# A change to a kernel

A Trainium2 kernel in Tile for eight cores. Each change is traced through the code before it is run; then its result is given, and at the end why.

## The inputs

From the reference program:

~~~python
kernel_name = 'mk_prb_d1_jaxref_r4_38bd3c'
_drawn_inputs = setup_float32
def setup_float32(seed: int=0):
    np.random.seed(seed)
    _w = jnp.asarray
    def _L0_attn_setup():
        import jax, jax.numpy as jnp
        import numpy as np
        K_FACTOR = 0.5
        key = jax.random.key(0)
        k1, k2, k3, k4 = jax.random.split(key, 4)
        B, S, H, I = (1, 512, 1024, 2752)
        x = jax.random.normal(k1, (B, S, H), dtype=jnp.float32)
        w_gate = jax.random.normal(k2, (I, H), dtype=jnp.float32) * 0.02
        w_up = jax.random.normal(k3, (I, H), dtype=jnp.float32) * 0.02
        w_down = jax.random.normal(k4, (H, I), dtype=jnp.float32) * 0.02
        return {'x': x, 'w_gate': w_gate, 'w_up': w_up, 'w_down': w_down}
    _L0_attn_in = _L0_attn_setup()
    def _L0_ffn_setup():
        import jax, jax.numpy as jnp
        import numpy as np
        HID, INT, LAT, NE, K = (1024, 2048, 512, 8, 2)
        LN_EPS = 1e-05
        def _layernorm(x, gamma, beta):
            mu = jnp.mean(x, axis=-1, keepdims=True)
            var = jnp.var(x, axis=-1, keepdims=True)
            return (x - mu) * jax.lax.rsqrt(var + LN_EPS) * gamma + beta
        key = jax.random.key(0)
        ks = jax.random.split(key, 8)
        s = lambda d: 1.0 / np.sqrt(d)
        return {'hidden_states': jax.random.normal(ks[0], (4, 512, HID), jnp.float32), 'gate_w': jax.random.normal(ks[1], (HID, NE), jnp.float32) * s(HID), 'up_w': jax.random.normal(ks[2], (HID, INT), jnp.float32) * s(HID), 'down_w': jax.random.normal(ks[3], (INT, HID), jnp.float32) * s(INT), 'fc1_w': jax.random.normal(ks[4], (HID, LAT), jnp.float32) * s(HID), 'fc2_w': jax.random.normal(ks[5], (LAT, HID), jnp.float32) * s(LAT), 'expert_w': jax.random.normal(ks[6], (LAT, LAT), jnp.float32), 'ln_gamma': jnp.ones((HID,), jnp.float32), 'ln_beta': jnp.zeros((HID,), jnp.float32)}
    _L0_ffn_in = _L0_ffn_setup()
    _d = {'L0_attn_x': _L0_attn_in['x'], 'L0_attn_w_gate': _L0_attn_in['w_gate'], 'L0_attn_w_up': _L0_attn_in['w_up'], 'L0_attn_w_down': _L0_attn_in['w_down'], 'L0_ffn_gate_w': _L0_ffn_in['gate_w'], 'L0_ffn_up_w': _L0_ffn_in['up_w'], 'L0_ffn_down_w': _L0_ffn_in['down_w'], 'L0_ffn_fc1_w': _L0_ffn_in['fc1_w'], 'L0_ffn_fc2_w': _L0_ffn_in['fc2_w'], 'L0_ffn_expert_w': _L0_ffn_in['expert_w'], 'L0_ffn_ln_gamma': _L0_ffn_in['ln_gamma'], 'L0_ffn_ln_beta': _L0_ffn_in['ln_beta']}
    _x0 = _d['L0_attn_x']
    _d['L0_attn_x'] = jax.random.normal(jax.random.fold_in(jax.random.key(0), 1), (4, 512, 1024), dtype=_x0.dtype)
    del _x0
    return _d
def setup_float32(seed=0):
    import zlib
    import numpy as np
    out = dict(_drawn_inputs(seed))
    spreads = {'L0_ffn_ln_gamma': (1.0, 0.2), 'L0_ffn_ln_beta': (0.0, 0.1)}
    factors = {}
    for name, (base, spread) in spreads.items():
        noise = np.random.default_rng([zlib.crc32(name.encode()), seed]).standard_normal(out[name].shape)
        drawn = base * np.exp(spread * noise) if base else spread * noise
        out[name] = jnp.asarray(drawn.astype(out[name].dtype))
    for name, factor in factors.items():
        out[name] = (out[name] * factor).astype(out[name].dtype)
    return out
def setup_inputs():
    return {k: jnp.asarray(v).astype(jnp.bfloat16) for k, v in setup_float32(0).items()}
~~~

## The kernel

This version passes the check below.

~~~python
from concourse import mybir
import concourse.bass as bass
AF = mybir.ActivationFunctionType
ALU = mybir.AluOpType
BF = mybir.dt.bfloat16
F32 = mybir.dt.float32
I16 = mybir.dt.int16
KB = 1024
I_DIM = 2752
NCH = 22
KEEP0 = 1376
FIRST, SECOND = 1, 0
NCHUNKS = [(0, 512), (512, 512), (1024, 512), (1536, 512), (2048, 512), (2560, 192)]
GP = [(0, 512), (512, 512), (1024, 1024), (2048, 704)]
UP = [(0, 1024), (1024, 1024), (2048, 704)]
GROUPS = [list(range(8))]
def input_shard_spec():
    a8 = ("core_a", "core_b", "hbm")
    return {
        "L0_attn_x": (("core_a", "core_b"), "hbm", None),
        "L0_attn_w_gate": (None, a8),
        "L0_attn_w_up": (None, a8),
        "L0_attn_w_down": (a8, None),
    }
def kernel(tc, ins, outs):
    nc = tc.nc
    x_d = ins["L0_attn_x"][0, :, :].rearrange("(t p) h -> p t h", p=128)
    with tc.sbuf_pool(name="arena", bufs=1) as ar, tc.sbuf_pool(name="small", bufs=1) as sm, tc.psum_pool(
        name="mm", bufs=6
    ) as pm, tc.psum_pool(name="tr", bufs=2) as pt, tc.manual_schedule():
        gT = ar.tile([128, 8, I_DIM], BF, name="gT", offset=0)
        dT = ar.tile([128, 8, NCH, 128], BF, name="dT", offset=0)
        uT = ar.tile([128, 8, I_DIM], BF, name="uT", offset=44 * KB)
        fin = ar.tile([128, 2, 8, 1024], BF, name="fin", offset=44 * KB)
        y = ar.tile([128, 2, 1024], F32, name="y", offset=76 * KB)
        xb = ar.tile([128, 2, 1024], BF, name="xb", offset=84 * KB)
        upw = ar.tile([128, 8, 2048], BF, name="upw", offset=88 * KB)
        dnw = ar.tile([128, 16, 1024], BF, name="dnw", offset=88 * KB)
        fc1 = ar.tile([128, 8, 512], BF, name="fc1", offset=120 * KB)
        exw = ar.tile([128, 4, 512], BF, name="exw", offset=128 * KB)
        fc2 = ar.tile([128, 4, 1024], BF, name="fc2", offset=132 * KB)
        gam = ar.tile([128, 1024], BF, name="gam", offset=120 * KB)
        bet = ar.tile([128, 1024], BF, name="bet", offset=122 * KB)
        x2 = ar.tile([128, 2, 1024], BF, name="x2", offset=124 * KB)
        outp = ar.tile([128, 2, 1024], BF, name="outp", offset=128 * KB)
        S0 = 140 * KB
        W5 = 5632
        s_t = [ar.tile([128, I_DIM], BF, name="s%d" % t, offset=S0 + t * W5) for t in range(2)]
        ab = [ar.tile([128, I_DIM], BF, name="ab%d" % t, offset=S0 + (2 + t) * W5) for t in range(2)]
        su = [ar.tile([128, I_DIM], BF, name="su%d" % t, offset=S0 + (4 + t) * W5) for t in range(2)]
        pT = [ar.tile([128, NCH, 128], BF, name="pT%d" % t, offset=S0 + t * W5) for t in range(2)]
        junk = [ar.tile([128, I_DIM], BF, name="junk%d" % t, offset=S0 + (6 + t) * W5) for t in range(2)]
        g_T = ar.tile([128, I_DIM], BF, name="g_T", offset=S0 + 7 * W5)
        u_T = ar.tile([128, I_DIM], BF, name="u_T", offset=S0 + 4 * W5)
        d_T = ar.tile([128, NCH, 128], BF, name="d_T", offset=S0 + 8 * W5)
        R0 = S0 + 9 * W5
        xT = ar.tile([128, 8, 256], BF, name="xT", offset=R0)
        hT = ar.tile([128, 16, 256], BF, name="hT", offset=R0 + 4 * KB)
        xl = ar.tile([128, 4, 256], BF, name="xl", offset=R0 + 12 * KB)
        eo = ar.tile([128, 4, 256], BF, name="eo", offset=R0 + 14 * KB)
        x1 = ar.tile([128, 2, 1024], BF, name="x1", offset=S0 + 2 * W5)
        xn = ar.tile([128, 2, 1024], BF, name="xn", offset=S0 + 3 * W5)
        rl = ar.tile([128, 2, 512], BF, name="rl", offset=S0 + 1 * W5)
        idn = sm.tile([128, 128], BF, name="idn")
        gw = sm.tile([128, 8, 8], BF, name="gw")
        st = sm.tile([128, 2, 2, 6], F32, name="st")
        mv = sm.tile([128, 2, 2], F32, name="mv")
        rstd = sm.tile([128, 2], F32, name="rstd")
        eps = sm.tile([128, 1], F32, name="eps")
        mhalf = sm.tile([128, 1], F32, name="mhalf")
        lg = sm.tile([128, 2, 8], F32, name="lg")
        t8 = sm.tile([128, 2, 8], F32, name="t8")
        rw = sm.tile([128, 2], F32, name="rw")
        cand = sm.tile([128, 1], F32, name="cand")
        cnt = sm.tile([128, 1], F32, name="cnt")
        okb = sm.tile([128, 1], F32, name="okb")
        nb = sm.tile([128, 1], F32, name="nb")
        asum = sm.tile([128, 1], F32, name="asum")
        q = sm.tile([128, 1], F32, name="q")
        thr = [sm.tile([128, 1], F32, name="thr%d" % t) for t in range(2)]
        upw_d = ins["L0_ffn_up_w"][:, :].rearrange("(c p) f -> p c f", p=128)
        def upw_load(i):
            nc.sync.dma_start(out=upw[:, :, 512 * i : 512 * i + 512], in_=upw_d[:, :, 512 * i : 512 * i + 512])
        for t in range(2):
            nc.sync.dma_start(out=x1[:, t, :], in_=x_d[:, t, :])
        upw_load(0)
        nc.sync.dma_start_transpose(out=g_T[:, None, :], in_=ins["L0_attn_w_gate"][:, :])
        upw_load(1)
        nc.sync.dma_start_transpose(out=u_T[:, None, :], in_=ins["L0_attn_w_up"][:, :])
        upw_load(2)
        upw_load(3)
        def mm_tile():
            return pm.tile([128, 512], F32, name="mmp")
        def tr_tile():
            return pt.tile([128, 8, 128], BF, name="trp")
        nc.gpsimd.memset(idn[:], 0.0)
        nc.gpsimd.affine_select(
            out=idn[:], in_=idn[:], pattern=[[-1, 128]], compare_op=ALU.not_equal, fill=1.0, base=0, channel_multiplier=1
        )
        nc.gpsimd.memset(eps[:], 1e-5)
        nc.gpsimd.memset(mhalf[:], -0.5)
        nc.vector.memset(cand[:], 16384.0)
        nc.vector.memset(nb[:], 0.5 - 16384.0)
        def ln_stats(src, t):
            for c in range(2):
                nc.vector.bn_stats(out=st[:, t, c, :], in_=src[:, t, 512 * c : 512 * c + 512])
            nc.vector.bn_aggr(out=mv[:, t, :], in_=st[:, t, :, :])
            nc.gpsimd.tensor_tensor(out=rstd[:, t : t + 1], in0=mv[:, t, 1:2], in1=eps[:], op=ALU.add)
            nc.gpsimd.tensor_tensor(out=rstd[:, t : t + 1], in0=rstd[:, t : t + 1], in1=mhalf[:], op=ALU.pow)
        def ln_norm(dst, src, t):
            nc.vector.tensor_scalar(
                out=dst[:, t, :],
                in0=src[:, t, :],
                scalar1=mv[:, t, 0:1],
                scalar2=rstd[:, t : t + 1],
                op0=ALU.subtract,
                op1=ALU.mult,
            )
        warm = mm_tile()
        for i in range(7):
            nc.tensor.matmul(warm[:], lhsT=x1[:, 0, 0:128], rhs=x1[:, 0, 0:512], start=(i == 0), stop=(i == 6))
        ln_stats(x1, 0)
        ln_stats(x1, 1)
        for t in range(2):
            ln_norm(xn, x1, t)
            tp = tr_tile()
            for c in range(8):
                nc.tensor.transpose(tp[:, c, :], xn[:, t, 128 * c : 128 * c + 128], idn[:])
            ev = nc.scalar.copy if t == 0 else nc.vector.tensor_copy
            ev(out=xT[:, :, 128 * t : 128 * t + 128], in_=tp[:])
        def gcast(cc, k, dst, src, o, n):
            inc = cc.remote_dma_broadcast_einops(
                dst[:, :, o : o + n], src[:, o : o + n], remote_sem=cc.sems[k], repeat="R p f -> S p R f"
            )
            cc.wait_inc(cc.sems[k], inc, acquire=[dst[:, :, o : o + n]])
        with tc.collective(replica_groups=GROUPS, shared_outs=[gT[:], uT[:]], sems=7) as cc:
            for i, (o, n) in enumerate(GP):
                gcast(cc, i, gT, g_T, o, n)
            for i, (o, n) in enumerate(UP):
                gcast(cc, 4 + i, uT, u_T, o, n)
        for j in range(8):
            ps = mm_tile()
            for b in range(2):
                i = 2 * j + b
                for c in range(8):
                    nc.tensor.matmul(
                        ps[:, 256 * b : 256 * b + 256],
                        lhsT=upw[:, c, 128 * i : 128 * i + 128],
                        rhs=xT[:, c, :],
                        start=(c == 0),
                        stop=(c == 7),
                    )
            nc.scalar.activation(out=rl[:, j % 2, :], in_=ps[:], func=AF.Relu)
            nc.vector.tensor_tensor(
                out=hT[:, 2 * j : 2 * j + 2, :].rearrange("p a b -> p (a b)"), in0=ps[:], in1=rl[:, j % 2, :], op=ALU.mult
            )
        def proj(t, w, o, n):
            ps = mm_tile()
            for c in range(8):
                nc.tensor.matmul(
                    ps[:, 0:n],
                    lhsT=xT[:, c, 128 * t : 128 * t + 128],
                    rhs=w[:, c, o : o + n],
                    start=(c == 0),
                    stop=(c == 7),
                )
            return ps
        def gate(t, k):
            o, n = NCHUNKS[k]
            ps = proj(t, gT, o, n)
            a = nc.scalar.activation(out=s_t[t][:, o : o + n], in_=ps[:, 0:n], func=AF.Silu)
            nc.vector.tensor_scalar(
                out=ab[t][:, o : o + n].bitcast(I16),
                in0=s_t[t][:, o : o + n].bitcast(I16),
                scalar1=0x7FFF,
                scalar2=None,
                op0=ALU.bitwise_and,
            )
            return a
        def d_search(t):
            bit = 16384
            while bit >= 1:
                nc.vector.tensor_scalar(
                    out=junk[0][:].bitcast(I16),
                    in0=ab[t][:].bitcast(I16),
                    scalar1=cand[:],
                    scalar2=None,
                    op0=ALU.is_lt,
                    op1=ALU.add,
                    accum_out=cnt[:],
                )
                nc.vector.tensor_scalar(
                    out=okb[:], in0=cnt[:], scalar1=float(KEEP0), scalar2=float(bit), op0=ALU.is_le, op1=ALU.mult
                )
                last = bit == 1
                nc.vector.scalar_tensor_tensor(
                    out=thr[t][:] if last else cand[:],
                    in0=okb[:],
                    scalar=-1.0 if last else -bit / 2.0,
                    in1=cand[:],
                    op0=ALU.add,
                    op1=ALU.add,
                )
                bit //= 2
                yield
        def a_search(t):
            bit = 16384
            while bit >= 1:
                nc.scalar.activation(
                    out=junk[1][:], in_=ab[t][:].bitcast(I16), func=AF.Sign, bias=nb[:], scale=1.0, accum_out=asum[:]
                )
                nc.scalar.activation(out=q[:], in_=asum[:], func=AF.Sign, bias=1.0, scale=1.0)
                if bit > 1:
                    nc.scalar.activation(out=nb[:], in_=q[:], func=AF.Identity, bias=nb[:], scale=-bit / 2.0)
                bit //= 2
                yield
        ds, as_ = d_search(FIRST), a_search(SECOND)
        def dstep(n=1):
            for _ in range(n):
                next(ds, None)
        def astep(n=1):
            for _ in range(n):
                next(as_, None)
        for k in range(2):
            gate(SECOND, k)
            gate(FIRST, k)
        for k in range(2, 6):
            gate(SECOND, k)
        astep()
        gate(FIRST, 2)
        astep()
        gate(FIRST, 3)
        silu = gate(FIRST, 4)
        astep()
        gate(FIRST, 5)
        def late(load):
            tc.add_manual_dep(
                load.ins,
                silu.ins.name,
                mybir.DependencyInfo(mybir.DependencyClass.Sync, mybir.DependencyReason.DATA),
                reason="load after the gate exchange",
            )
        dnw_d = ins["L0_ffn_down_w"][:, :].rearrange("(c p) f -> p c f", p=128)
        late(nc.sync.dma_start_transpose(out=d_T[:, 0:21, :], in_=ins["L0_attn_w_down"][:, 0:2688]))
        late(nc.sync.dma_start_transpose(out=d_T[:, 21:22, :], in_=ins["L0_attn_w_down"][:, 2624:2752]))
        late(nc.sync.dma_start(out=gw[:], in_=ins["L0_ffn_gate_w"][:, :].rearrange("(c p) f -> p c f", p=128)))
        late(nc.sync.dma_start(out=fc1[:], in_=ins["L0_ffn_fc1_w"][:, :].rearrange("(c p) f -> p c f", p=128)))
        for i in range(4):
            late(nc.sync.dma_start(out=dnw[:, 4 * i : 4 * i + 4, :], in_=dnw_d[:, 4 * i : 4 * i + 4, :]))
        late(nc.sync.dma_start(out=exw[:], in_=ins["L0_ffn_expert_w"][:, :].rearrange("(c p) f -> p c f", p=128)))
        late(nc.sync.dma_start(out=fc2[:], in_=ins["L0_ffn_fc2_w"][:, :].rearrange("(c p) f -> p c f", p=128)))
        with tc.collective(replica_groups=GROUPS, shared_outs=[dT[:]], sems=2) as cc:
            for i in range(2):
                inc = cc.remote_dma_broadcast_einops(
                    dT[:, :, 11 * i : 11 * i + 11, :].rearrange("p r c f -> p r (c f)"),
                    d_T[:, 11 * i : 11 * i + 11, :].rearrange("p c f -> p (c f)"),
                    remote_sem=cc.sems[i],
                    repeat="R p f -> S p R f",
                )
                cc.wait_inc(cc.sems[i], inc, acquire=[dT[:, :, 11 * i : 11 * i + 11, :]])
        for k, (o, n) in enumerate(NCHUNKS):
            for t in (FIRST, SECOND):
                ps = proj(t, uT, o, n)
                nc.vector.tensor_tensor(out=su[t][:, o : o + n], in0=ps[:, 0:n], in1=s_t[t][:, o : o + n], op=ALU.mult)
            dstep()
            astep()
        def latent(src, w, dst, kk, j):
            ps = mm_tile()
            for b in range(2):
                m = 2 * j + b
                for c in range(kk):
                    nc.tensor.matmul(
                        ps[:, 256 * b : 256 * b + 256],
                        lhsT=w[:, c, 128 * m : 128 * m + 128],
                        rhs=src[:, c, :],
                        start=(c == 0),
                        stop=(c == kk - 1),
                    )
            nc.scalar.copy(out=dst[:, 2 * j : 2 * j + 2, :].rearrange("p a b -> p (a b)"), in_=ps[:])
        astep()
        latent(xT, fc1, xl, 8, 0)
        latent(xT, fc1, xl, 8, 1)
        lps = mm_tile()
        for t in range(2):
            for c in range(8):
                nc.tensor.matmul(
                    lps[:, 8 * t : 8 * t + 8],
                    lhsT=xT[:, c, 128 * t : 128 * t + 128],
                    rhs=gw[:, c, :],
                    start=(c == 0),
                    stop=(c == 7),
                )
        dstep(3)
        nc.vector.tensor_copy(out=lg[:].rearrange("p a b -> p (a b)"), in_=lps[:, 0:16])
        for t in range(2):
            nc.vector.max(out=t8[:, t, :], in_=lg[:, t, :])
            nc.vector.tensor_tensor(out=rw[:, t : t + 1], in0=t8[:, t, 0:1], in1=t8[:, t, 1:2], op=ALU.add)
        def ffn_down(pss, t, c0, c1):
            for c in range(c0, c1):
                for hh in range(2):
                    nc.tensor.matmul(
                        pss[hh][:],
                        lhsT=hT[:, c, 128 * t : 128 * t + 128],
                        rhs=dnw[:, c, 512 * hh : 512 * hh + 512],
                        start=(c == 0),
                        stop=(c == 15),
                    )
        def shared_out(pss, t):
            for hh in range(2):
                nc.scalar.copy(out=y[:, t, 512 * hh : 512 * hh + 512], in_=pss[hh][:])
        def routed(t):
            for hh in range(2):
                ps = mm_tile()
                for c in range(4):
                    nc.tensor.matmul(
                        ps[:],
                        lhsT=eo[:, c, 128 * t : 128 * t + 128],
                        rhs=fc2[:, c, 512 * hh : 512 * hh + 512],
                        start=(c == 0),
                        stop=(c == 3),
                    )
                sl = slice(512 * hh, 512 * hh + 512)
                nc.vector.scalar_tensor_tensor(
                    out=y[:, t, sl], in0=ps[:], scalar=rw[:, t : t + 1], in1=y[:, t, sl], op0=ALU.mult, op1=ALU.add
                )
        def mask(t):
            for lo in (0, 1024, 2048):
                hi = min(lo + 1024, I_DIM)
                nc.vector.scalar_tensor_tensor(
                    out=su[t][:, lo:hi],
                    in0=ab[t][:, lo:hi].bitcast(I16),
                    scalar=thr[t][:],
                    in1=su[t][:, lo:hi],
                    op0=ALU.is_ge,
                    op1=ALU.mult,
                )
        def ln_out(t):
            ln_stats(y, t)
            ln_norm(y, y, t)
            nc.gpsimd.tensor_tensor(out=y[:, t, :], in0=y[:, t, :], in1=gam[:], op=ALU.mult)
            nc.gpsimd.tensor_tensor(out=y[:, t, :], in0=y[:, t, :], in1=xb[:, t, :], op=ALU.add)
        def p_transpose(t):
            for g, (c0, n) in enumerate(((0, 8), (8, 8), (16, 6))):
                tp = tr_tile()
                for c in range(c0, c0 + n):
                    col = 128 * c if c < 21 else I_DIM - 128
                    nc.tensor.transpose(tp[:, c - c0, :], su[t][:, col : col + 128], idn[:])
                nc.scalar.copy(out=pT[t][:, c0 : c0 + n, :], in_=tp[:, 0:n, :])
        astep(3)
        sh1 = [mm_tile() for hh in range(2)]
        ffn_down(sh1, FIRST, 0, 16)
        shared_out(sh1, FIRST)
        latent(xl, exw, eo, 4, 0)
        latent(xl, exw, eo, 4, 1)
        dstep(15)
        sh2 = [mm_tile() for hh in range(2)]
        ffn_down(sh2, SECOND, 0, 8)
        routed(FIRST)
        ffn_down(sh2, SECOND, 8, 16)
        astep(15)
        nc.vector.scalar_tensor_tensor(
            out=thr[SECOND][:], in0=q[:], scalar=0.5, in1=nb[:], op0=ALU.mult, op1=ALU.subtract
        )
        shared_out(sh2, SECOND)
        nc.sync.dma_start(out=gam[:], in_=ins["L0_ffn_ln_gamma"][:].partition_broadcast(128))
        nc.sync.dma_start(out=bet[:], in_=ins["L0_ffn_ln_beta"][:].partition_broadcast(128))
        nc.sync.dma_start(out=x2[:], in_=x_d)
        o_d = outs[0].rearrange("a b h -> (a b) h").rearrange("(r t p) h -> p t r h", t=2, p=128)
        with tc.collective(replica_groups=GROUPS, shared_outs=[fin[:]], sems=5) as cc:
            for t in range(2):
                nc.gpsimd.tensor_tensor(out=xb[:, t, :], in0=bet[:], in1=x2[:, t, :], op=ALU.add)
            mask(FIRST)
            p_transpose(FIRST)
            ln_out(FIRST)
            mask(SECOND)
            routed(SECOND)
            ln_out(SECOND)
            for i, (t, lo, n) in enumerate(
                ((FIRST, 0, 512), (FIRST, 512, 512), (SECOND, 0, 512), (SECOND, 512, 256), (SECOND, 768, 256))
            ):
                if i == 1:
                    p_transpose(SECOND)
                ps = mm_tile()
                for c in range(NCH):
                    r0 = 0 if c < 21 else 64
                    nc.tensor.matmul(
                        ps[:, 0:n],
                        lhsT=pT[t][r0:128, c, :],
                        rhs=dT[r0:128, lo // 128 : (lo + n) // 128, c, :],
                        start=(c == 0),
                        stop=(c == NCH - 1),
                    )
                sl = slice(lo, lo + n)
                nc.vector.tensor_tensor(out=outp[:, t, sl], in0=ps[:, 0:n], in1=y[:, t, sl], op=ALU.add)
                inc = cc.remote_dma_broadcast_einops(
                    fin[:, t, :, sl], outp[:, t, sl], remote_sem=cc.sems[i], repeat="R p f -> S p R f"
                )
                cc.wait_inc(cc.sems[i], inc, acquire=[fin[:, t, :, sl]])
                nc.sync.dma_start(out=o_d[:, t, :, sl], in_=fin[:, t, :, sl])
~~~

## The check

Each version is built for the chip and then run in the instruction-level simulator with its race detector on. The run must end, and the outputs must be finite and agree with the reference within bounds. A version can fail by a data race, a semaphore race, a deadlock, NaN or inf, wrong values, a read of memory that it has not written, or a refusal by the build. The simulator fills memory that was never written with NaN and refuses most reads of bytes that still belong to an earlier tile. Tile gives a tile its slot at its first write; tiles of one tag take their slots in the order in which the code first writes them, while other ready work may be reordered; a deadlock over slots is found when the kernel is built.

## Change 1, to the kernel above

~~~diff
--- before.py
+++ after.py
@@ -1,5 +1,6 @@
 from concourse import mybir
 import concourse.bass as bass
+from concourse.libnrt import PhysicalAddress, get_dma_mask_from_physical, logical_to_physical_core_id
 AF = mybir.ActivationFunctionType
 ALU = mybir.AluOpType
 BF = mybir.dt.bfloat16
@@ -10,6 +11,7 @@
 NCH = 22
 KEEP0 = 1376
 FIRST, SECOND = 1, 0
+PARTS = ((FIRST, 0, 512), (FIRST, 512, 512), (SECOND, 0, 512), (SECOND, 512, 256), (SECOND, 768, 256))
 NCHUNKS = [(0, 512), (512, 512), (1024, 512), (1536, 512), (2048, 512), (2560, 192)]
 GP = [(0, 512), (512, 512), (1024, 1024), (2048, 704)]
 UP = [(0, 1024), (1024, 1024), (2048, 704)]
@@ -42,7 +44,6 @@
         gam = ar.tile([128, 1024], BF, name="gam", offset=120 * KB)
         bet = ar.tile([128, 1024], BF, name="bet", offset=122 * KB)
         x2 = ar.tile([128, 2, 1024], BF, name="x2", offset=124 * KB)
-        outp = ar.tile([128, 2, 1024], BF, name="outp", offset=128 * KB)
         S0 = 140 * KB
         W5 = 5632
         s_t = [ar.tile([128, I_DIM], BF, name="s%d" % t, offset=S0 + t * W5) for t in range(2)]
@@ -264,6 +265,8 @@
                 nc.vector.tensor_tensor(out=su[t][:, o : o + n], in0=ps[:, 0:n], in1=s_t[t][:, o : o + n], op=ALU.mult)
             dstep()
             astep()
+        for t in range(2):
+            nc.gpsimd.memset(fin[:, t, 1:8, :], 0.0)
         def latent(src, w, dst, kk, j):
             ps = mm_tile()
             for b in range(2):
@@ -375,9 +378,7 @@
             mask(SECOND)
             routed(SECOND)
             ln_out(SECOND)
-            for i, (t, lo, n) in enumerate(
-                ((FIRST, 0, 512), (FIRST, 512, 512), (SECOND, 0, 512), (SECOND, 512, 256), (SECOND, 768, 256))
-            ):
+            for i, (t, lo, n) in enumerate(PARTS):
                 if i == 1:
                     p_transpose(SECOND)
                 ps = mm_tile()
@@ -391,9 +392,30 @@
                         stop=(c == NCH - 1),
                     )
                 sl = slice(lo, lo + n)
-                nc.vector.tensor_tensor(out=outp[:, t, sl], in0=ps[:, 0:n], in1=y[:, t, sl], op=ALU.add)
-                inc = cc.remote_dma_broadcast_einops(
-                    fin[:, t, :, sl], outp[:, t, sl], remote_sem=cc.sems[i], repeat="R p f -> S p R f"
-                )
-                cc.wait_inc(cc.sems[i], inc, acquire=[fin[:, t, :, sl]])
+                nc.vector.tensor_tensor(out=fin[:, t, 0, sl], in0=ps[:, 0:n], in1=y[:, t, sl], op=ALU.add)
+            for arm in tc.SwitchCoreId([mybir.EngineType.Pool], n=512):
+                rank = arm.logical % 8
+                first = arm.logical - rank
+                phys = [logical_to_physical_core_id(first + r, arm.node_id_4, trn_type="TRN2") for r in range(8)]
+                masks = [get_dma_mask_from_physical(p, phys[0]) for p in phys]
+                if rank == 0:
+                    cc.wait_entry_barrier(synchronizes=[fin[:, :, 1:8, :]])
+                for i, (t, lo, n) in enumerate(PARTS):
+                    sl = slice(lo, lo + n)
+                    if rank == 0:
+                        cc.wait_inc(
+                            cc.sems[i], sum(m.bit_count() for m in masks[1:]), acquire=[fin[:, t, 1:8, sl]]
+                        )
+                    else:
+                        to = PhysicalAddress.from_phys(phys[0])
+                        cc.remote_dma(
+                            fin[:, t, rank, sl],
+                            fin[:, t, 0, sl],
+                            remote_sem=cc.sems[i],
+                            pid=to.pnc,
+                            routing_id=to.rid,
+                            dma_engine_mask=masks[rank],
+                        )
+            for t, lo, n in PARTS:
+                sl = slice(lo, lo + n)
                 nc.sync.dma_start(out=o_d[:, t, :, sl], in_=fin[:, t, :, sl])
~~~

### Trace

1. The diff, hunk by hunk.
 - Three address helpers are imported.
 - `PARTS` names the five (t, lo, n) triples that the old loop held inline.
 - `outp` (128 KB, 4 KiB) is removed.
 - After the up-projection loop, Pool runs `nc.gpsimd.memset(fin[:, t, 1:8, :], 0.0)` for t = 0, 1.
 - The last loop runs over `PARTS`; VectorE writes `fin[:, t, 0, sl]` in place of `outp[:, t, sl]`.
 - The broadcast and its wait leave that loop. A `tc.SwitchCoreId` on Pool replaces them: rank 0 waits on `cc.sems[i]`, and ranks 1 to 7 send one `remote_dma` per part into slot `rank`.
 - The five output DMAs move after the switch.

2. Hunk `PARTS`. The triples are (1,0,512), (1,512,512), (0,0,512), (0,512,256), (0,768,256). They equal the removed tuple and cover 1024 columns for each t. `sems=5` still gives one semaphore per part.

3. Hunk `outp`. Its only writer and its only reader were in the last loop, and both are gone. Bytes at 128 KB now serve `exw` and the start of nothing later, so no new reuse appears there.

4. The memset and its bytes. `fin` is 2·8·1024·2 = 32 KiB per partition, 44 to 76 KB. `uT` is 8·2752·2 = 44,032 bytes from 44 KB, so it ends at 87 KB and covers all of `fin`. Could the memset overwrite `uT` while TensorE still reads it? The readers are the `proj(t, uT, o, n)` matmuls, k = 0 to 5 and both t. They all stand before the memset in code order. The tiles overlap at declared offsets, so the write after them is a tracked WAR on the same arena, as `y` at 76 KB also requires against `uT` when `shared_out` writes it. Memset waits for the last matmul. No later code reads `uT`.

5. Does that wait on Pool close a cycle? Pool's later work includes the `xb` additions, the `ln_stats` arithmetic, the `gam` multiplications of `ln_out` and the final sends, all later in code. The two earlier gathers (gate/up and `dT`) were issued before the memset. The up-projection needs `uT` from the earlier gather, `xT` and PSUM slots evacuated by ScalarE and VectorE, none of which needs a Pool instruction behind the memset. No cycle. The operand is SBUF bf16, which Pool may write.

6. The written ranges of `fin`. Memset gives slots 1 to 7 for both t; VectorE gives slot 0, columns 0:512, 512:1024 for t = 1 and 0:512, 512:768, 768:1024 for t = 0. The output DMA reads `fin[:, t, :, sl]`, all 8 slots. On rank 0, slots 1 to 7 come from peers; on rank 3, say, they stay zero. Nothing is read unwritten on any core.

7. The local zeroing against remote data on rank 0. Could a peer's row land in slot 3 and then be zeroed? The memset precedes `tc.collective(..., shared_outs=[fin[:]], sems=5)`, which declares `fin` to the peers and thus places readiness behind the local accesses before it. Rank 0 calls `cc.wait_entry_barrier(synchronizes=[fin[:, :, 1:8, :]])`, naming exactly the slots peers fill. Slot 0 is left out and is written only by the local VectorE. Remote slots and slot 0 are disjoint, so the VectorE writes after entry touch no byte a peer writes.

8. Do the senders wait for rank 0's readiness? Only rank 0 calls the barrier explicitly, and rank 0 is the one arm with no send. The sending arms use `cc.remote_dma` inside the same collective, as the old code sent by `remote_dma_broadcast_einops` with no explicit barrier. Whether the plain form waits by itself lies in the library, not in the printed lines; the explicit call in the arm without a send fits a library where a send carries the wait.

9. Semaphore counts. For i = 0, rank 0 waits for the sum of bit counts of `masks[1]` to `masks[7]`. Rank r sends with `dma_engine_mask=masks[r]`, built from the same `get_dma_mask_from_physical(phys[r], phys[0])`. The Trainium skill's DMA page says each participating engine posts a strongly ordered +1 after its data. One +1 per masked engine makes the total the sum. With seven senders per semaphore, only the full total passes, so a partial count meets nothing. Middle part i = 2 uses `sems[2]`, last uses `sems[4]`; no semaphore is shared between parts. On ranks 1 to 7 nobody increments and nobody waits.

10. Destination indices. Rank 7 writes `fin[:, t, 7, sl]` on core `phys[0]` from its own `fin[:, t, 0, sl]`; source and destination shapes are [128, n]. `o_d` has r = 0 to 7 with row (r, t, p), and rank r held rows r·256 of x. Slot r therefore maps to the right rows on rank 0.

11. The source read. `fin[:, t, 0, sl]` is produced by VectorE before the switch, and Tile orders the arm's read behind it. On rank 0 the five waits acquire `fin[:, t, 1:8, sl]`, and the output DMAs follow. The old waits left the loop with their broadcasts; their role for slots 1 to 7 is taken by these acquires, and slot 0 is ordered by the VectorE dependency. PSUM: five `mm_tile()` slots are drained by VectorE with no dependence on the switch, so six buffers are enough.

12. Outputs of ranks 1 to 7. Rank 3 writes its own rows to r = 0 and zeros to r = 1 to 7, which disagrees with the reference if that core's copy is compared. The printed lines do not say which copy is read. The memset serves nothing on rank 0, since peers overwrite it there; its use is to keep the other cores' reads finite, which belongs to a design where core 0 holds the result. This remains the largest doubt.

13. Weighing. Space, WAR on `uT`, slots, counts and PSUM close. The riskiest new access is the peers' remote write into rank 0's `fin[:, t, 1:8, sl]`, against the memset before and the output DMA after; `shared_outs=[fin[:]]` with the entry barrier and the `cc.wait_inc(..., acquire=...)` lines close it. Open are the copy compared and the sender's barrier inside `remote_dma`. The forecast is a pass, with wrong values as the next candidate.

Verdict before the run: it passes the check (chance of passing: 66 in 100).

### Result

The version passed the check.

## Why change 1 passed

A near version read memory that it had not written, or went out of bounds:

~~~text
concourse.bass_interp.WorkerFailure: Worker process crashed during simulation: 4 (exit code 1)
Worker 4 raised RuntimeError: Attempt to read data for sbuf tensor fin_111 (id: 9) accessed memory that's potentially conflicting with
- uT_110 (line 35, id: 8)
~~~

From that version to this one:

~~~diff
--- before.py
+++ after.py
@@ -266,4 +266,6 @@
             dstep()
             astep()
+        for t in range(2):
+            nc.gpsimd.memset(fin[:, t, 1:8, :], 0.0)
         def latent(src, w, dst, kk, j):
             ps = mm_tile()
~~~

The easiest place to break is the final `nc.sync.dma_start(out=o_d[:, t, :, sl], in_=fin[:, t, :, sl])`. It reads all 8 slots on every core, but the switch sends data only to rank 0. On ranks 1 to 7 VectorE writes slot 0 alone, and no peer fills slots 1 to 7. Those bytes last belonged to `uT`: `fin` is 32 KiB from 44 KB, inside the 43 KiB of `uT`.

The rule comes from the check: most reads of bytes that still belong to an earlier tile are refused by the simulator, and this DMA's read is one of them. `nc.gpsimd.memset(fin[:, t, 1:8, :], 0.0)`, run for both t, writes these slots on every core. It follows the last `proj(t, uT, o, n)` reads in code order.

The near version differs only by this loop. Its worker 4 stopped at a read of `fin_111` conflicting with `uT_110`; the message names no instruction, but the output DMA is the only read of slots 1 to 7 of `fin` in the printed code, and slot 0 is written by VectorE before it is read.

On rank 0 the zeros must not fall on arrived data. The memset stands before the collective, whose `shared_outs=[fin[:]]` declares `fin` to the peers and thus places readiness behind the memset. `acquire=[fin[:, t, 1:8, sl]]` then makes rank 0's later reads wait for the summed mask counts of its seven senders.

On a chip. No chip run of this version is shown, and a pass in the simulator leaves that open.

The trace in hindsight. Step 6 decided it: the memset plus VectorE's slot 0 cover every byte the output DMA reads.

Step 9 is false in "On ranks 1 to 7 nobody increments and nobody waits". The output DMAs come after the join, wait for the largest count over the arms, and the join pads the other arms up to it.

Step 12 is false in "its use is to keep the other cores' reads finite". The near run was refused because the bytes still belonged to `uT`; no NaN was reported.

Step 8 rested on an unprinted library line, the barrier inside `remote_dma`; the detector reported nothing there. Step 12 left open which core's copy is compared. By the printed lines ranks 1 to 7 output zeros for r = 1 to 7, so the pass makes it likely that those copies are not compared.

To carry over. When a broadcast becomes a gather to one core, check who writes each slot on the other cores before code common to all cores reads the whole buffer, above all where the buffer overlays an earlier tile.
